# A change to a kernel

A Trainium2 kernel in raw Bass. Each change is traced through the code before it is run; then its result is given, and at the end why.

## The inputs

From the reference program:

~~~python
kernel_name = 'mk_adj_resnorm_d2_adj_r2_a623fd'
_drawn_inputs = setup_inputs
def setup_inputs(seed: int=0):
    np.random.seed(seed)
    _w = jnp.asarray
    def _rec_inputs():
        import jax
        import jax.numpy as jnp
        _gk = jax.random.key(seed)
        x = -0.000929 + 1 * jax.random.normal(jax.random.fold_in(_gk, 1), (8192, 64), jnp.float32)
        _a = jax.random.bernoulli(jax.random.fold_in(_gk, 2), 0.000488281, (8192, 8192))
        _a = jnp.logical_or(_a, jnp.swapaxes(_a, -1, -2))
        _a = jnp.logical_or(_a, jnp.eye(8192, dtype=bool))
        _af = _a.astype(jnp.float32)
        adj = _af
        return (x, adj)
    x, adj = _rec_inputs()
    def _L0_gnn_setup():
        import jax, jax.numpy as jnp
        import numpy as np
        N, D_IN, D_OUT = (8192, 64, 64)
        AVG_DEG = 32.0
        L2_EPS = 1e-12
        key = jax.random.key(seed)
        kx, ka, kw, kb = jax.random.split(key, 4)
        X = jax.random.normal(kx, (N, D_IN), dtype=jnp.float32)
        adj = (jax.random.uniform(ka, (N, N)) < AVG_DEG / N).astype(jnp.float32)
        bound = 1.0 / np.sqrt(2 * D_IN)
        W = jax.random.uniform(kw, (2 * D_IN, D_OUT), dtype=jnp.float32, minval=-bound, maxval=bound)
        b = jax.random.uniform(kb, (D_OUT,), dtype=jnp.float32, minval=-bound, maxval=bound)
        return {'X': X, 'adj': adj, 'W': W, 'b': b}
    _L0_gnn_all = _L0_gnn_setup()
    _L0_gnn_in = {k: v for k, v in _L0_gnn_all.items() if k in ('W', 'b')}
    del _L0_gnn_all
    def _L1_gnn_setup():
        import jax, jax.numpy as jnp
        import numpy as np
        N = 8192
        F = 64
        O = 64
        key = jax.random.key(seed)
        k1, k2, k3 = jax.random.split(key, 3)
        features = jax.random.normal(k1, (N, F), dtype=jnp.float32)
        adj = jax.random.uniform(k2, (N, N), dtype=jnp.float32)
        W = jax.random.normal(k3, (O, 2 * F), dtype=jnp.float32)
        return {'features': features, 'adj': adj, 'W': W}
    _L1_gnn_all = _L1_gnn_setup()
    _L1_gnn_in = {k: v for k, v in _L1_gnn_all.items() if k in ('W',)}
    del _L1_gnn_all
    return {'x': x, 'adj': adj, 'L0_gnn_W': _L0_gnn_in['W'], 'L0_gnn_b': _L0_gnn_in['b'], 'L1_gnn_W': _L1_gnn_in['W']}
def setup_inputs(seed=0):
    import zlib
    import numpy as np
    out = dict(_drawn_inputs(seed))
    spreads = {}
    factors = {'L0_gnn_b': 2.874}
    for name, (base, spread) in spreads.items():
        noise = np.random.default_rng([zlib.crc32(name.encode()), seed]).standard_normal(out[name].shape)
        drawn = base * np.exp(spread * noise) if base else spread * noise
        out[name] = jnp.asarray(drawn.astype(out[name].dtype))
    for name, factor in factors.items():
        out[name] = (out[name] * factor).astype(out[name].dtype)
    return out
~~~

## The kernel

This version passes the check below. Parts that the changes do not touch are left out, as marked.

~~~python
from contextlib import ExitStack
import concourse.bass as bass
from concourse import mybir
F32 = mybir.dt.float32
F16 = mybir.dt.float16
BF16 = mybir.dt.bfloat16
FP8 = mybir.dt.float8e4
U8 = mybir.dt.uint8
U16 = mybir.dt.uint16
U32 = mybir.dt.uint32
I32 = mybir.dt.int32
ALU = mybir.AluOpType
ACT = mybir.ActivationFunctionType
AX_X = mybir.AxisListType.X
N = 8192
F = 64
P = 128
NB = N // P
CH = 2048
NC = N // CH
CB = CH // P
R = 6
BR = 4
NE = NB // BR
START = [0, 12, 20, 28, 36, 44, 52]
LAG = 4
NQ = len(START)
W = 8
HP = 2 * F
XW = HP + 1
GW = HP + XW
PK = P // 8
PKW = PK // 4
TG = 8
NA = 4
NV = NB // TG
VR = 6
BIT4 = 0x40404040
EPS = 1e-5
XS = 2.0 ** 11
GS = 2.0 ** 7
CS = 2 * XS
XSQ_MAX, XSQ_MIN = 1000.0, 2.0 ** -14
W_MAX = 7.9
ROUND = 8388608.0
def low(q):
    return max(0, START[q] - LAG)
def seg(slot):
    return max(q for q in range(NQ) if START[q] <= slot)
def row_seg(n):
    return seg(min(n + 1, NB - 1))
TAIL = low(NQ - 1)
WIDTH = [W] * (NQ - 1) + [NB - TAIL]
ROWS = [START[s + 1] - 1 for s in range(NQ - 1)] + [NB]
BASE = [sum(ROWS[t] * WIDTH[t] * PKW for t in range(s)) for s in range(NQ + 1)]
def piece(slot):
    q = seg(slot)
    end = START[q + 1] if q + 1 < NQ else NB
    j, steps = slot - START[q], end - START[q]
    return j * ROWS[q - 1] // steps, (j + 1) * ROWS[q - 1] // steps
PIECE = max(piece(n)[1] - piece(n)[0] for n in range(START[1], NB))
def turn(slot):
    return slot - START[1]
class Links:
    def __init__(self, eng, sem):
        self.eng, self.sem, self.n = eng, sem, 0
    def __call__(self, ins):
        self.n += 1
        ins.then_inc(self.sem, 1)
        self.eng.wait_ge(self.sem, self.n)
class LoopLinks:
    def __init__(self, eng, sem, settle, base):
        self.eng, self.sem, self.settle, self.base, self.n = eng, sem, settle, base, 0
    def __call__(self, ins):
        self.n += 1
        ins.then_inc(self.sem, 1)
        value = self.base + self.n
        if not isinstance(value, int):
            self.eng.compute_val(value)
            self.settle(self.eng)
        self.eng.wait_ge(self.sem, value)
    def at(self, base):
        self.base, self.n = base, 0
def gnn_kernel(nc, x, adj, w0, b0, w1, out):
    ctx = ExitStack()
    with ctx:
        def sb(name, shape, dt):
            return ctx.enter_context(nc.sbuf_tensor(name, shape, dt))
        def ps(name, shape, dt):
            return ctx.enter_context(nc.psum_tensor(name, shape, dt))
        def sem(name):
            return ctx.enter_context(nc.semaphore(name))
# ... lines 93 to 96 left out
        store = sb("store", [P, BASE[NQ]], U32)
        u_sb = sb("u_sb", [P, PIECE * W, P], FP8)
        xh = sb("xh", [P, NB, GW + 1], F16)
        xl = sb("xl", [P, NB, 2 * F], F32)
        agg = sb("agg", [P, 2, BR, GW], F32)
# ... lines 102 to 114 left out
        bad = sb("bad", [P, 4], F32)
        bad_i = sb("bad_i", [1, 1], I32)
        ident = sb("ident", [P, P], F32)
        id8 = sb("id8", [P, P], FP8)
# ... lines 119 to 134 left out
        acc = xl[:, :, F:2 * F]
        g_hi, g_lo = (xh[:, :, i * F:(i + 1) * F] for i in range(2))
        x_hi, x_lo = (xh[:, :, HP + i * F:HP + (i + 1) * F] for i in range(2))
        scratch = store[:, BASE[NQ] - CB * F:BASE[NQ]].bitcast(F32).rearrange("p (b f) -> p b f", f=F)
        v_sb = a_in[:, :, :].rearrange("p c i -> p (c i)").bitcast(FP8).rearrange(
# ... lines 140 to 144 left out
        u_ps = ps("u_ps", [P, 2, 512], F32)
        c_ps = ps("c_ps", [P, BR, P], F32)
        z_ps = ps("z_ps", [P, BR, P], F32)
        v_ps = [t[:, :, :].rearrange("p a b -> p (a b)").rearrange("p (k f) -> p k f", f=HP)
                for t in (u_ps, p_ps, s_ps)]
        u_rows = v_ps[0]
        z_flat = z_ps[:, :, :].rearrange("p k i -> p (k i)")
        s_in = [sem(f"s_in{i}") for i in range(R)]
# ... lines 153 to 171 left out
        s_ups = sem("s_ups")
        s_uadd = sem("s_uadd")
        s_mean = sem("s_mean")
        s_catps = sem("s_catps")
# ... lines 176 to 194 left out
        s_o_dve = sem("s_o_dve")
        s_out = [sem(f"s_out{i}") for i in range(4)]
        s_bad = sem("s_bad")
        s_badps = sem("s_badps")
        s_flag = sem("s_flag")
        s_dve = sem("s_dve")
        s_pool = sem("s_pool")
# ... lines 202 to 205 left out
        def words(ap):
            return ap.rearrange("p b i -> p (b i)").bitcast(U32).rearrange("p (b w) -> p b w", w=P // 4)
        pk_w = pk[:, :, :].rearrange("p s i -> p (s i)").bitcast(U32).rearrange("p (s w) -> p s w", s=2)
        def stored(s, row, rows):
            w = WIDTH[s] * PKW
            return store[:, BASE[s] + row * w:BASE[s] + (row + rows) * w]
        def lows(n):
            return low(row_seg(n))
        agg_flat = agg[:, :, :, :].rearrange("p a k f -> p (a k f)")
        hs_flat = half_sum[:, :, :].rearrange("p n c -> p (n c)")
# ... lines 216 to 223 left out
        GQ = NB // BR
# ... lines 225 to 233 left out
        g_catps = sem("g_catps")
        g_catt = sem("g_catt")
        g_zps = sem("g_zps")
        g_z = sem("g_z")
        g_var = sem("g_var")
        g_root = sem("g_root")
        g_o = sem("g_o")
        g_out = sem("g_out")
        def count(eng, value):
            if not isinstance(value, int):
                eng.compute_val(value)
            return value
        def settle(eng):
            eng.wait_ge(s_const, 1)
        def if_bad(eng, general):
            eng.wait_ge(s_flag, 1)
            verdict = eng.value_load(bad_i[0:1, 0:1], min_val=0, max_val=P)
            with eng.If(verdict != 0):
                for i in range(4):
                    eng.wait_ge(s_out[i], 16 * NV // 4)
                general()
        block = ctx.enter_context(nc.Block())
        @block.sync
        def _(sp):
            for n in range(NB):
                for c in range(NC):
                    t = n * NC + c
                    if t >= R:
                        sp.wait_ge(s_e, t - R + 1)
                        sp.wait_ge(s_half, t - R + 1)
                    sp.dma_start(a_in[:, t % R, :], adj_v[n, :, c * CH:(c + 1) * CH]).then_inc(s_in[t % R], 16)
            for g in range(NV):
                if g < NA:
                    sp.wait_ge(s_o, g + 1)
                else:
                    sp.wait_ge(s_o_dve, g - NA + 1)
                sp.dma_start(out_g[g, :, :, :], o_sb[:, g % 4, :, :]).then_inc(s_out[g % 4], 16)
            for i in range(4):
                sp.wait_ge(s_out[i], 16 * NV // 4)
            def general_sp():
                sp.sem_inc(g_out, 16)
                for q in range(NC):
                    sp.dma_start(g_feat[:, q * CB:(q + 1) * CB, 0:F], x_v[:, q * CB:(q + 1) * CB, :]).then_inc(g_x, 16)
                for layer in range(2):
                    with sp.Fori(0, NB) as n:
                        for c in range(NC):
                            sp.wait_ge(g_tps, n * GQ + (layer * NB * GQ + 1))
                            sp.dma_start(a_in[:, c, :], adj_v[bass.ds(n, 1), :, c * CH:(c + 1) * CH]
                                         .rearrange("a p c -> (a p) c")).then_inc(g_in[c], 16)
                with sp.Fori(0, NE) as e:
                    sp.wait_ge(g_o, e + 1)
                    sp.dma_start(out_v[bass.ds(e, 1), :, :, :].rearrange("a p k f -> (a p) k f"),
                                 o_sb[:, 0, 0:BR, :]).then_inc(g_out, 16)
                sp.wait_ge(g_out, 16 * NE + 16)
            if_bad(sp, general_sp)
        @block.tensor
        def _(pe):
            def pack_chunk(n, c):
                pe.wait_ge(s_e, n * NC + c + 1)
                if c % 2 == 0 and n:
                    pe.wait_ge(s_pk, (n - 1) * 2 + c // 2 + 1)
                for b in range(CB):
                    at = ((c % 2) * CB + b) * PK
                    last = nc.tensor.matmul(p_ps[:, c // 2, at:at + PK], e8[:, c, b * P:(b + 1) * P],
                                            pow_bf[:, :], start=True, stop=True)
                last.then_inc(s_pps, 1)
            def sum_quarter(n, i):
                if i % 2 == 0:
                    pe.wait_ge(s_t, n * 2 + i // 2 + 1)
                if i == 0 and n >= 2:
                    pe.wait_ge(s_agg, n - 1)
                if n == 0:
                    pe.wait_ge(s_xlo, i + 1)
                for b in range(i * CB, (i + 1) * CB):
                    at = 0 if b < lows(n) else HP
                    last = nc.tensor.matmul(s_ps[:, n % 2, at:GW], t_sb[:, b, :], xh[:, b, at:GW],
                                            start=(b == 0), stop=False)
                if i == 3:
                    last = nc.tensor.matmul(s_ps[:, n % 2, HP:GW], id8[:, :], xh[:, n, HP:GW],
                                            start=False, stop=True)
                if i % 2:
                    last.then_inc(s_sum, 1)
            def catch_up(n, half_of):
                q, (r0, r1) = seg(n), piece(n)
                if half_of == 0:
                    pe.wait_ge(s_u, turn(n) + 1)
                    if turn(n):
                        pe.wait_ge(s_uadd, turn(n))
                half = (r1 - r0 + 1) // 2
                for r in (range(half), range(half, r1 - r0))[half_of]:
                    for b in range(W):
                        for part in range(2):
                            last = nc.tensor.matmul(u_rows[:, r, 0:F], u_sb[:, r * W + b, :],
                                                    xh[:, low(q - 1) + b, part * F:(part + 1) * F],
                                                    start=(b + part == 0), stop=(b + part == W))
                    if r == r1 - r0 - 1:
                        last.then_inc(s_ups, 1)
            def transpose_cat(e):
                pe.wait_ge(s_mean, e + 1)
                if e:
                    pe.wait_ge(s_ht, e)
                for k in range(BR):
                    last = nc.tensor.transpose(c_ps[:, k, :], xl[:, e * BR + k, :], ident[:, :])
                last.then_inc(s_catps, 1)
            def dense_products(src, w, bias):
                for k in range(BR):
                    last = nc.tensor.matmul(z_flat[:, k * F:(k + 1) * F], src[:, k, :], w[:, :],
                                            start=True, stop=not bias)
                    if bias:
                        last = nc.tensor.matmul(z_flat[:, k * F:(k + 1) * F], ones_f[0:1, :], b0_sb[0:1, :],
                                                start=False, stop=True)
                return last
            def dense(e):
                pe.wait_ge(s_catt, e + 1)
                if e:
                    pe.wait_ge(s_acc, e)
                if e == 0:
                    pe.wait_ge(s_b0, 1)
                nc.tensor.matmul(z_flat[:, 0:BR * F], ones_bf[:, :], b0_rows[:, :, :].rearrange("p k f -> p (k f)"),
                                 start=True, stop=False)
                for k in range(BR):
                    last = nc.tensor.matmul(z_flat[:, k * F:(k + 1) * F], cat_t[:, k, :], w0_sb[:, :],
                                            start=False, stop=(k == BR - 1))
                last.then_inc(s_zps, 1)
            def transpose_h(e):
                pe.wait_ge(s_hn, e + 1)
                for k in range(BR):
                    last = nc.tensor.transpose(c_ps[0:F, k, :], h_sb[:, k, :], ident[:, :])
                last.then_inc(s_htps, 1)
            def dense_h(e):
                pe.wait_ge(s_ht, e + 1)
                if e == 0:
                    pe.wait_ge(s_w2, 1)
                for k in range(BR):
                    last = nc.tensor.matmul(z_ps[:, k, :], h_t[:, k, :], w2_sb[:, :], start=True, stop=True)
                last.then_inc(s_gps, 1)
            def tail_sums(j):
                pe.wait_ge(s_v, j + 1)
                if j >= 3:
                    pe.wait_ge(s_vadd, j - 2)
                at = TAIL + (j // NV) * W
                for r in range(TG):
                    for b in range(W):
                        if j < NV:
                            last = nc.tensor.matmul(v_ps[j % 3][:, r, :], v_sb[:, j % VR, r * W + b, :],
                                                    xh[:, at + b, 0:HP], start=(b == 0), stop=(b == W - 1))
                            continue
                        for part in range(2):
                            last = nc.tensor.matmul(v_ps[j % 3][:, r, 0:F], v_sb[:, j % VR, r * W + b, :],
                                                    xh[:, at + b, part * F:(part + 1) * F],
                                                    start=(b + part == 0), stop=(b + part == W))
                last.then_inc(s_vps, 1)
            def general_pe():
                for t in (g_tps, g_use, g_catps):
                    pe.sem_inc(t, 1)
                for layer in range(2):
                    w, bias = ((w0_sb, True), (w1_sb, False))[layer]
                    def transpose_group(n, g):
                        if g % (GQ // NC) == 0:
                            pe.wait_ge(g_in[g * NC // GQ], n * 16 + (layer * NB + 1) * 16)
                        if g >= 2:
                            pe.wait_ge(g_tsb, n * GQ + (layer * NB * GQ + g))
                        for b in range(BR):
                            col = (g * BR + b) * P
                            last = nc.tensor.transpose(tf_ps[g % 2][:, b, :],
                                                       a_in[:, col // CH, col % CH:col % CH + P], ident[:, :])
                        last.then_inc(g_tps, 1)
                    pe.wait_ge(g_ready, layer * NE + 1)
                    with pe.Fori(0, NB) as n:
# ... lines 403 to 405 left out
                        for g in range(GQ):
# ... lines 407 to 409 left out
                            for b in range(BR):
                                last = nc.tensor.matmul(s_ps[:, 0, 0:F + 1], g_t[:, g % 2, b, :],
                                                        g_feat[:, g * BR + b, :],
                                                        start=(g == 0 and b == 0), stop=(g == GQ - 1 and b == BR - 1))
                            last.then_inc(g_use, 1)
                    with pe.Fori(0, NE) as e:
                        b = e + layer * NE
                        pe.wait_ge(g_cat, b + 1)
                        for k in range(BR):
                            last = nc.tensor.transpose(c_ps[:, k, :], cat[:, k, :], ident[:, :])
                        last.then_inc(g_catps, 1)
                        pe.wait_ge(g_catt, b + 1)
# ... lines 422 to 424 left out
            pe.wait_ge(s_w, 80)
            nc.tensor.transpose(c_ps[:, 0, 0:F], w1_raw[:, :], ident[0:F, 0:F])
            for i in range(2):
                last = nc.tensor.transpose(c_ps[0:F, 1 + i, 0:F], w1_raw[:, i * F:(i + 1) * F], ident[0:F, 0:F])
            last.then_inc(s_w1t, 1)
            pe.wait_ge(s_w1, 1)
            for n in range(NB):
# ... lines 432 to 434 left out
                for c in range(NC):
# ... lines 436 to 438 left out
                    if n == START[seg(n)] and n and c == 0:
                        pe.wait_ge(s_glo, low(seg(n)) // BR)
                    if n:
                        sum_quarter(n - 1, c)
# ... lines 443 to 451 left out
            pe.wait_ge(s_agg, NB)
            pe.wait_ge(s_uadd, NB - START[1])
            tail_sums(0)
            transpose_cat(e)
# ... lines 456 to 465 left out
            pe.wait_ge(s_glo, NE)
            for j in range(NV, 2 * NV):
                tail_sums(j)
                if j == NV + 4:
                    pe.wait_ge(s_bad, 1)
                    nc.tensor.matmul(c_ps[0:1, 0, 0:1], bad[:, 0:1], ones_f[:, 0:1], start=True,
                                     stop=True).then_inc(s_badps, 1)
            if_bad(pe, general_pe)
        @block.scalar
        def _(act):
# ... lines 476 to 481 left out
            def sum_codes(n, c):
                t = n * NC + c
                act.wait_ge(s_in[t % R], 16 * (t // R + 1))
                if t >= 2:
                    act.wait_ge(s_half, t - 1)
                nc.scalar.activation(junk[:, t % 2, :], halves[t % R], ACT.Copy, scale=1.0 / 128,
                                     accum_out=half_sum[:, n, c:c + 1]).then_inc(s_half, 1)
            def take_packed(n, h):
                act.wait_ge(s_pps, n * NC + 2 * h + 2)
                if n >= 2:
                    act.wait_ge(s_t, (n - 2) * 2 + h + 1)
                    act.wait_ge(s_store, n - 1)
                nc.scalar.copy(pk[:, n % 2, h * 512:(h + 1) * 512], p_ps[:, h, :]).then_inc(s_pk, 1)
            def take_sums(n):
                e, k = n // BR, n % BR
                act.wait_ge(s_sum, n * 2 + 2)
                if k == 0 and e >= 2:
                    act.wait_ge(s_acc, e - 1)
                at = 0 if lows(n) else HP
                nc.scalar.copy(agg[:, e % 2, k, at:GW], s_ps[:, n % 2, at:GW]).then_inc(s_agg, 1)
            def take_cat(e):
                act.wait_ge(s_catps, e + 1)
                if e:
                    act.wait_ge(s_zps, e)
                nc.scalar.copy(cat_t[:, :, :].rearrange("p k i -> p (k i)"),
                               c_ps[:, :, :].rearrange("p k i -> p (k i)")).then_inc(s_catt, 1)
            def take_z(e):
                act.wait_ge(s_zps, e + 1)
                if e:
                    act.wait_ge(s_hn, e)
                nc.scalar.activation(r_sb[:, :, :].rearrange("p k f -> p (k f)"), z_flat[:, 0:BR * F],
                                     ACT.Relu).then_inc(s_r, 1)
            def take_h(e):
                act.wait_ge(s_htps, e + 1)
                if e:
                    act.wait_ge(s_gps, e)
                nc.scalar.copy(h_t[:, :, :].rearrange("p k i -> p (k i)"),
                               c_ps[0:F, :, :].rearrange("p k i -> p (k i)")).then_inc(s_ht, 1)
            def take_g(e):
                act.wait_ge(s_gps, e + 1)
                nc.scalar.copy(g_hi[:, e * BR:(e + 1) * BR, :], z_ps[:, :, 0:F]).then_inc(s_ghi, 1)
            def split_x(q):
                act.wait_ge(s_x[q], 16)
                nc.scalar.activation(x_hi[:, q * CB:(q + 1) * CB, :], x_in[:, q * CB:(q + 1) * CB, :],
                                     ACT.Copy, scale=XS).then_inc(s_xhi, 1)
            def squares(g):
                act.wait_ge(s_vadd, NV + g + 1)
                if g >= 4:
                    act.wait_ge(s_fvar, g - 3)
                nc.scalar.activation(sqf[:, g % 4, :, :], acc[:, g * TG:(g + 1) * TG, :], ACT.Square
                                     ).then_inc(s_sq, 1)
            def finish(g):
                act.wait_ge(s_froot, g + 1)
                for k in range(TG):
                    n = g * TG + k
                    last = nc.scalar.activation(o_sb[:, g % 4, k, :], acc[:, n, :], ACT.Copy,
                                                scale=fvar[:, 1, n:n + 1])
                last.then_inc(s_o, 1)
            def general_act():
                act.sem_inc(g_tsb, 1)
                for layer in range(2):
# ... lines 543 to 550 left out
                    with act.Fori(0, NE) as e:
                        b = e + layer * NE
                        act.wait_ge(g_catps, b + 2)
                        nc.scalar.copy(cat_t[:, :, :], c_ps[:, :, :]).then_inc(g_catt, 1)
                        act.wait_ge(g_zps, b + 1)
                        nc.scalar.activation(r_sb[:, :, :].rearrange("p k i -> p (k i)"), z_flat[:, 0:BR * F],
                                             ACT.Copy if layer else ACT.Relu).then_inc(g_z, 1)
            act.wait_ge(s_w1t, 1)
            nc.scalar.copy(w1_sb[:, :], c_ps[:, 0, 0:F])
            nc.scalar.copy(w2_sb[:, 0:F], c_ps[0:F, 2, 0:F])
            nc.scalar.copy(w2_sb[:, F:2 * F], c_ps[0:F, 1, 0:F]).then_inc(s_w1, 1)
            for n in range(NB):
                e, k = n // BR - 1, n % BR
# ... lines 564 to 595 left out
            take_g(e)
            for g in range(NV - 1):
                squares(g)
                if 1 <= g <= NA:
                    finish(g - 1)
            if_bad(act, general_act)
        @block.vector
        def _(dve):
# ... lines 604 to 607 left out
            for g in range(6, -1, -1):
                link(nc.vector.scalar_tensor_tensor(out=pow_f[:, :], in0=pow_f[:, :], scalar=2.0,
                                                    in1=ident[:, g * PK:(g + 1) * PK], op0=ALU.mult, op1=ALU.add))
            nc.vector.tensor_scalar(id8[:, :], ident[:, :], 2.0, None, ALU.mult, saturate=False)
            nc.vector.tensor_copy(pow_bf[:, :], pow_f[:, :]).then_inc(s_pow, 1)
            link(nc.vector.memset(xh[:, :, 2 * HP:GW], XS))
            def split_x(q):
                dve.wait_ge(s_xhi, q + 1)
                cols = slice(q * CB, (q + 1) * CB)
                nc.vector.scalar_tensor_tensor(out=x_lo[:, cols, :], in0=x_in[:, cols, :], scalar=XS,
                                               in1=x_hi[:, cols, :], op0=ALU.mult,
                                               op1=ALU.subtract).then_inc(s_xlo, 1)
            def guard_x(q):
                cols = slice(q * CB, (q + 1) * CB)
                link(nc.vector.tensor_tensor(scratch, x_in[:, cols, :], x_in[:, cols, :], ALU.mult))
                link(nc.vector.tensor_reduce(xsq[:, cols], scratch, AX_X, ALU.add))
            def centre_w(w, rows, one):
                if one:
                    link(nc.vector.tensor_tensor(w[0:F, :], w[0:F, :], ident[0:F, 0:F], ALU.add))
                link(nc.vector.tensor_reduce(small[0:rows, 0, 0:1], w, AX_X, ALU.add))
                link(nc.vector.tensor_scalar(small[0:rows, 0, 0:1], small[0:rows, 0, 0:1], 1.0 / F, None, ALU.mult))
                link(nc.vector.tensor_tensor(w, w, small[0:rows, 0, 0:1].to_broadcast([rows, F]), ALU.subtract))
            def weights():
                dve.wait_ge(s_w1, 1)
                centre_w(w1_sb[:, :], P, True)
                centre_w(w2_sb[:, 0:F], F, False)
                centre_w(w2_sb[:, F:2 * F], F, True)
                link(nc.vector.memset(bad[:, 1:2], 0.0))
                link(nc.vector.tensor_tensor(q_sb[0:F, 0, :], w2_sb[:, 0:F], w2_sb[:, 0:F], ALU.mult))
                link(nc.vector.tensor_reduce(bad[0:F, 1:2], q_sb[0:F, 0, :], AX_X, ALU.max))
                link(nc.vector.tensor_scalar(w2_sb[:, 0:F], w2_sb[:, 0:F], GS, None, ALU.mult))
                nc.vector.tensor_scalar(w2_sb[:, F:2 * F], w2_sb[:, F:2 * F], 2 * GS / CS, None,
                                        ALU.mult).then_inc(s_w2, 1)
            def bias():
                link(nc.vector.memset(ones_bf[:, :], 1.0))
                link(nc.vector.tensor_copy(b0_rest[:, :], b0_sb[:, :]))
                link(nc.vector.memset(b0_sum[:, :], 0.0))
                for i in range(3):
                    link(nc.vector.tensor_copy(b0_part[:, :], b0_rest[:, :]))
                    link(nc.vector.tensor_copy(b0_one[:, :], b0_part[:, :]))
                    link(nc.vector.scalar_tensor_tensor(out=b0_sum[:, :], in0=b0_one[:, :], scalar=ident[0:3, i:i + 1],
                                                        in1=b0_sum[:, :], op0=ALU.mult, op1=ALU.add))
                    link(nc.vector.tensor_tensor(b0_rest[:, :], b0_rest[:, :], b0_one[:, :], ALU.subtract))
                nc.vector.tensor_copy(b0_rows[:, :, :], b0_sum[:, :].unsqueeze(1).to_broadcast([3, BR, F])
                                      ).then_inc(s_b0, 1)
            def compare(n, c):
                t = n * NC + c
                dve.wait_ge(s_in[t % R], 16 * (t // R + 1))
                if t >= NC:
                    dve.wait_ge(s_pps, t - NC + 1)
                nc.vector.tensor_scalar(e8[:, c, :], a_in[:, t % R, :], 1.0, None, ALU.is_equal,
                                        saturate=False).then_inc(s_e, 1)
            def unpack_planes(plane, src):
                for g in range(8):
                    op, by = (ALU.logical_shift_left, 6 - g) if g < 7 else (ALU.logical_shift_right, 1)
                    ins = nc.vector.tensor_scalar(plane(g), src, by, BIT4, op, ALU.bitwise_and)
                return ins
            def unpack(n, h):
                dve.wait_ge(s_pk, n * 2 + h + 1)
                if n:
                    dve.wait_ge(s_sum, (n - 1) * 2 + h + 1)
                half = slice(h * NB // 2, (h + 1) * NB // 2)
                dst = words(t_sb[:, half, :])
                unpack_planes(lambda g: dst[:, :, g * PKW:(g + 1) * PKW],
                              pk_w[:, n % 2, :].rearrange("p (b w) -> p b w", w=PKW)[:, half, :]).then_inc(s_t, 1)
            def unpack_piece(n):
                q, (r0, r1) = seg(n), piece(n)
                dve.wait_ge(s_store, r1)
                if turn(n):
                    dve.wait_ge(s_ups, turn(n))
                dst = words(u_sb[:, 0:(r1 - r0) * W, :])
                unpack_planes(lambda g: dst[:, :, g * PKW:(g + 1) * PKW],
                              stored(q - 1, r0, r1 - r0).rearrange("p (b w) -> p b w", w=PKW)).then_inc(s_u, 1)
            def add_piece(n):
                r0, r1 = piece(n)
                dve.wait_ge(s_ups, turn(n) + 1)
                dve.wait_ge(s_acc, (r1 - 1) // BR + 1)
                if turn(n):
                    dve.wait_ge(s_uadd, turn(n))
                rows = acc[:, r0:r1, :]
                nc.vector.tensor_tensor(rows, u_rows[:, 0:r1 - r0, 0:F], rows, ALU.add).then_inc(s_uadd, 1)
            def mean(e):
                rows = slice(e * BR, (e + 1) * BR)
                dve.wait_ge(s_agg, (e + 1) * BR)
                par = e % 2
                link(nc.vector.tensor_copy(dcol[:, rows], agg[:, par, :, 2 * HP:GW].rearrange("p k o -> p (k o)")))
                link(nc.vector.reciprocal(small[:, 0, :], dcol[:, rows]))
                link(nc.vector.tensor_tensor(s_sb[:, :, :], agg[:, par, :, HP:HP + F], agg[:, par, :, HP + F:2 * HP],
                                             ALU.add))
                nc.vector.tensor_tensor(acc[:, rows, :], s_sb[:, :, :], bc(small[:, 0, :], BR),
                                        ALU.mult).then_inc(s_mean, 1)
            def norm(e):
                dve.wait_ge(s_r, e + 1)
                for k in range(BR):
                    ins = nc.vector.scalar_tensor_tensor(out=q_sb[:, k, :], in0=r_sb[:, k, :], scalar=1.0,
                                                         in1=r_sb[:, k, :], op0=ALU.mult, op1=ALU.mult,
                                                         accum_out=small[:, 1, k:k + 1])
                link(ins)
                nc.vector.tensor_scalar(small[:, 1, :], small[:, 1, :], 1e-24, None, ALU.max).then_inc(s_var, 1)
            def residual(e):
                dve.wait_ge(s_root, e * 2 + 1)
                for k in range(BR):
                    ins = nc.vector.scalar_tensor_tensor(out=y_sb[:, k, :], in0=r_sb[:, k, :],
                                                         scalar=small[:, 2, k:k + 1], in1=x_in[:, e * BR + k, :],
                                                         op0=ALU.mult, op1=ALU.add, accum_out=small[:, 3, k:k + 1])
                link(ins)
                link(nc.vector.tensor_scalar(small[:, 4, :], small[:, 3, :], 1.0 / F, None, ALU.mult))
                for k in range(BR):
                    ins = nc.vector.scalar_tensor_tensor(out=q_sb[:, k, :], in0=y_sb[:, k, :],
                                                         scalar=small[:, 4, k:k + 1], in1=y_sb[:, k, :],
                                                         op0=ALU.subtract, op1=ALU.mult,
                                                         accum_out=small[:, 5, k:k + 1])
                link(ins)
                nc.vector.tensor_scalar(small[:, 5, :], small[:, 5, :], 1.0 / F, EPS, ALU.mult,
                                        ALU.add).then_inc(s_var, 1)
            def normalise(e):
                dve.wait_ge(s_root, e * 2 + 2)
                if e:
                    dve.wait_ge(s_htps, e)
                for k in range(BR):
                    ins = nc.vector.tensor_scalar(h_sb[:, k, :], y_sb[:, k, :], small[:, 4, k:k + 1],
                                                  small[:, 6, k:k + 1], ALU.subtract, ALU.mult)
                ins.then_inc(s_hn, 1)
            def low_part(e):
                rows = slice(e * BR, (e + 1) * BR)
                dve.wait_ge(s_ghi, e + 1)
                nc.vector.tensor_tensor(g_lo[:, rows, :], z_ps[:, :, 0:F], g_hi[:, rows, :],
                                        ALU.subtract).then_inc(s_glo, 1)
            def begin_acc(e):
                par = e % 2
                known = [k for k in range(BR) if lows(e * BR + k)]
                if known:
                    ks = slice(known[0], BR)
                    link(nc.vector.tensor_tensor(s_sb[:, ks, :], agg[:, par, ks, 0:F], agg[:, par, ks, F:HP], ALU.add))
                for k in range(BR):
                    n = e * BR + k
                    if k in known:
                        ins = nc.vector.scalar_tensor_tensor(out=acc[:, n, :], in0=z_ps[:, k, F:2 * F],
                                                             scalar=dcol[:, n:n + 1], in1=s_sb[:, k, :],
                                                             op0=ALU.mult, op1=ALU.add)
                    else:
                        ins = nc.vector.tensor_scalar(acc[:, n, :], z_ps[:, k, F:2 * F], dcol[:, n:n + 1], None,
                                                      ALU.mult)
                ins.then_inc(s_acc, 1)
            def unpack_tail(j):
                g, i = j % NV, j // NV
                if j >= VR:
                    dve.wait_ge(s_vps, j - VR + 1)
                dst = v_sb[:, j % VR, :, :].rearrange("p b i -> p (b i)").bitcast(U32).rearrange(
                    "p (r b w) -> p r b w", r=TG, w=P // 4)
                src = stored(NQ - 1, g * TG, TG).rearrange("p (r b w) -> p r b w", r=TG, w=PKW)
                unpack_planes(lambda t: dst[:, :, :, t * PKW:(t + 1) * PKW],
                              src[:, :, i * W:(i + 1) * W, :]).then_inc(s_v, 1)
            def add_tail(j):
                dve.wait_ge(s_vps, j + 1)
                if j >= NV:
                    dve.wait_ge(s_vadd, j)
                rows = acc[:, (j % NV) * TG:(j % NV + 1) * TG, :]
                ins = nc.vector.tensor_tensor(rows, v_ps[j % 3][:, :, 0:F], rows, ALU.add)
                if j < NV:
                    link(ins)
                    ins = nc.vector.tensor_tensor(rows, v_ps[j % 3][:, :, F:HP], rows, ALU.add)
                ins.then_inc(s_vadd, 1)
            def variance(g):
                rows = slice(g * TG, (g + 1) * TG)
                dve.wait_ge(s_sq, g + 1)
                link(nc.vector.tensor_reduce(fvar[:, 1, rows], sqf[:, g % 4, :, :], AX_X, ALU.add))
                nc.vector.scalar_tensor_tensor(out=fvar[:, 1, rows], in0=fvar[:, 1, rows], scalar=1.0 / F,
                                               in1=fvar[:, 0, rows], op0=ALU.mult, op1=ALU.add).then_inc(s_fvar, 1)
            def last_variance():
                rows = slice(NB - TG, NB)
                dve.wait_ge(s_vadd, 2 * NV)
                dve.wait_ge(s_fvar, NV - 4)
                for n in range(NB - TG, NB):
                    ins = nc.vector.scalar_tensor_tensor(out=sqf[:, (NV - 1) % 4, n % TG, :], in0=acc[:, n, :], scalar=1.0,
                                                         in1=acc[:, n, :], op0=ALU.mult, op1=ALU.mult,
                                                         accum_out=fvar[:, 1, n:n + 1])
                link(ins)
                nc.vector.scalar_tensor_tensor(out=fvar[:, 1, rows], in0=fvar[:, 1, rows], scalar=1.0 / F,
                                               in1=fvar[:, 0, rows], op0=ALU.mult, op1=ALU.add).then_inc(s_fvar, 1)
            def scale_rows(g):
                rows = slice(g * TG, (g + 1) * TG)
                dve.wait_ge(s_froot, g + 1)
                dve.wait_ge(s_out[g % 4], 16)
                nc.vector.tensor_tensor(o_sb[:, g % 4, :, :], acc[:, rows, :], bc(fvar[:, 1, rows], TG),
                                        ALU.mult).then_inc(s_o_dve, 1)
            def verdict():
                dve.wait_ge(s_half, NB * NC)
                tmp = u_sb[:, :, :].rearrange("p b i -> p (b i)").bitcast(F32)
                r_hs, sums, want = tmp[:, 0:NB * NC], tmp[:, NB * NC:NB * NC + NB], tmp[:, NB * NC + NB:NB * NC + 2 * NB]
                link(nc.vector.tensor_scalar(r_hs, hs_flat, ROUND, None, ALU.add))
                link(nc.vector.tensor_scalar(r_hs, r_hs, ROUND, None, ALU.subtract))
                link(nc.vector.tensor_tensor(r_hs, r_hs, hs_flat, ALU.not_equal))
                link(nc.vector.tensor_reduce(bad[:, 0:1], r_hs, AX_X, ALU.max))
                link(nc.vector.tensor_reduce(sums, half_sum[:, :, :], AX_X, ALU.add))
                link(nc.vector.tensor_scalar(want, dcol[:, :], 1.0 / CS, -1.0, ALU.mult, ALU.add))
                link(nc.vector.scalar_tensor_tensor(out=sums, in0=want, scalar=127.0, in1=sums, op0=ALU.mult,
                                                    op1=ALU.not_equal))
                link(nc.vector.tensor_reduce(bad[:, 2:3], sums, AX_X, ALU.max))
                link(nc.vector.tensor_scalar(sums, xsq[:, :], XSQ_MAX, None, ALU.is_gt))
                link(nc.vector.tensor_scalar(want, xsq[:, :], XSQ_MIN, None, ALU.is_lt))
                link(nc.vector.tensor_tensor(sums, sums, want, ALU.max))
                link(nc.vector.tensor_reduce(bad[:, 3:4], sums, AX_X, ALU.max))
                link(nc.vector.tensor_scalar(bad[:, 1:2], bad[:, 1:2], W_MAX * W_MAX, None, ALU.is_gt))
                link(nc.vector.tensor_reduce(sums[:, 0:1], bad[:, :], AX_X, ALU.max))
                nc.vector.tensor_copy(bad[:, 0:1], sums[:, 0:1]).then_inc(s_bad, 1)
            for n in range(NB):
                e, k = n // BR - 1, n % BR
                compare(n, 0)
                if n:
                    unpack(n - 1, 0)
                if e >= 0 and k == 3:
                    normalise(e)
                if n > START[1]:
                    add_piece(n - 1)
                compare(n, 1)
                if n == 0:
                    split_x(0)
                if n >= START[1]:
                    unpack_piece(n)
                if e >= 0 and k == 2:
# ... lines 829 to 857 left out
            dve.wait_ge(s_store, NB)
            unpack_tail(0)
            unpack_tail(1)
            mean(e)
            unpack_tail(2)
            unpack_tail(3)
            add_tail(0)
            unpack_tail(4)
            norm(e)
            add_tail(1)
            unpack_tail(5)
            residual(e)
            add_tail(2)
            normalise(e)
            unpack_tail(6)
            add_tail(3)
            unpack_tail(7)
            add_tail(4)
            low_part(e)
            begin_acc(e)
            add_tail(5)
            unpack_tail(8)
            add_tail(6)
            unpack_tail(9)
            dve.wait_ge(s_acc, NE)
            add_tail(7)
            link(nc.vector.tensor_scalar(fvar[:, 0, :], dcol[:, :], 2 * GS / CS, None, ALU.mult))
            link(nc.vector.scalar_tensor_tensor(out=fvar[:, 0, :], in0=fvar[:, 0, :], scalar=EPS, in1=fvar[:, 0, :],
                                                op0=ALU.mult, op1=ALU.mult))
            unpack_tail(10)
            unpack_tail(11)
            verdict()
            for g in range(NV):
                if g >= 4:
                    variance(g - 1)
                if g >= NA + 2:
                    scale_rows(g - 2)
                add_tail(NV + g)
                if g < 4:
                    unpack_tail(g + 12)
                if 1 <= g < 4:
                    variance(g - 1)
            last_variance()
            scale_rows(NV - 2)
            scale_rows(NV - 1)
            dve.wait_ge(s_badps, 1)
            nc.vector.tensor_copy(bad_i[0:1, 0:1], c_ps[0:1, 0, 0:1]).then_inc(s_flag, 1)
            def general_dve():
                MEAN1, FINISH1, FINISH2 = 5, 9, 5
                gl = LoopLinks(dve, s_dve, settle, link.n)
                gb = link.n
                sm = g_small
                def mean1_steps(total, deg, rows, scale):
                    gl(nc.vector.tensor_scalar(degp1[:, bass.ds(rows, BR)], deg, scale, 1.0, ALU.mult, ALU.add))
                    gl(nc.vector.reciprocal(rdeg2[:, bass.ds(rows, BR)], degp1[:, bass.ds(rows, BR)]))
                    gl(nc.vector.tensor_scalar(sm[:, 1, :], degp1[:, bass.ds(rows, BR)], 1.0, None, ALU.max))
                    gl(nc.vector.reciprocal(sm[:, 2, :], sm[:, 1, :]))
                    gl(nc.vector.scalar_tensor_tensor(out=nsum[:, :, :], in0=total, scalar=scale,
                                                      in1=cat[:, :, 0:F], op0=ALU.mult, op1=ALU.add))
                    return nc.vector.tensor_tensor(cat[:, :, F:2 * F], nsum[:, :, :], bc(sm[:, 2, :], BR), ALU.mult)
                def centre(src):
                    gl(nc.vector.tensor_reduce(sm[:, 5, :], src, AX_X, ALU.add))
                    gl(nc.vector.tensor_scalar(sm[:, 5, :], sm[:, 5, :], 1.0 / F, None, ALU.mult))
                    gl(nc.vector.tensor_tensor(y_sb[:, :, :], src, bc(sm[:, 5, :], BR), ALU.subtract))
                def variances(y):
                    gl(nc.vector.tensor_tensor(q_sb[:, :, :], y, y, ALU.mult))
                    gl(nc.vector.tensor_reduce(sm[:, 6, :], q_sb[:, :, :], AX_X, ALU.add))
                    nc.vector.tensor_scalar(sm[:, 6, :], sm[:, 6, :], 1.0 / F, EPS, ALU.mult,
                                            ALU.add).then_inc(g_var, 1)
                dve.sem_inc(g_took, 1)
                dve.wait_ge(g_x, 16 * NC)
                nc.vector.memset(g_feat[:, :, F:F + 1], 1.0).then_inc(g_ready, 1)
                for layer in range(2):
                    with dve.Fori(0, NB) as n:
                        this = count(dve, (n + (layer * NB + 1)) * GQ + 1)
                        settle(dve)
                        dve.wait_ge(g_use, this)
                        nc.vector.tensor_copy(g_agg[:, bass.ds(n, 1), :].rearrange("p a f -> p (a f)"),
                                              s_ps[:, 0, 0:F + 1]).then_inc(g_took, 1)
                    dve.wait_ge(g_took, (layer + 1) * NB + 1)
                    with dve.Fori(0, NE) as e:
                        b = e + layer * NE
                        per = MEAN1 + FINISH1 if layer == 0 else FINISH2
                        gl.at(e * (per + 1) + gb)
# ... lines 942 to 955 left out
                        if layer == 0:
                            gl(nc.vector.tensor_tensor(q_sb[:, :, :], r_sb[:, :, :], r_sb[:, :, :], ALU.mult))
                            gl(nc.vector.tensor_reduce(sm[:, 3, :], q_sb[:, :, :], AX_X, ALU.add))
                            nc.vector.tensor_scalar(sm[:, 3, :], sm[:, 3, :], 1e-24, None, ALU.max).then_inc(g_var, 1)
                            dve.wait_ge(g_root, e * 2 + 1)
                            gl(nc.vector.tensor_tensor(y_sb[:, :, :], r_sb[:, :, :], bc(sm[:, 4, :], BR), ALU.mult))
                            gl(nc.vector.tensor_tensor(r_sb[:, :, :], y_sb[:, :, :], cat[:, :, 0:F], ALU.add))
                            centre(r_sb[:, :, :])
                            variances(y_sb[:, :, :])
# ... lines 965 to 980 left out
        def _(pool):
            link = Links(pool, s_pool)
            link(nc.gpsimd.memset(ident[:, :], 0.0))
            nc.gpsimd.memset(ones_f[:, :], 1.0)
            link(nc.gpsimd.memset(minus_half[:, :], -0.5))
            nc.gpsimd.affine_select(out=ident[:, :], in_=ident[:, :], compare_op=ALU.not_equal, fill=1.0,
                                    base=0, pattern=[[-1, P]], channel_multiplier=1).then_inc(s_const, 1)
            for q in range(NC):
                pool.dma_start(x_in[:, q * CB:(q + 1) * CB, :], x_v[:, q * CB:(q + 1) * CB, :]).then_inc(s_x[q], 16)
            def root(i, e):
                pool.wait_ge(s_var, e * 2 + i + 1)
                src, dst = ((1, 2), (5, 6))[i]
                nc.gpsimd.tensor_tensor(small[:, dst, :], small[:, src, :], minus_half[:, 0:BR],
                                        ALU.pow).then_inc(s_root, 1)
            def keep(n):
                pool.wait_ge(s_pk, n * 2 + 2)
                for s in range(row_seg(n), NQ):
                    at = low(s) * PKW
                    ins = nc.gpsimd.tensor_copy(stored(s, n, 1), pk_w[:, n % 2, at:at + WIDTH[s] * PKW])
                ins.then_inc(s_store, 1)
            def final_root(g):
                pool.wait_ge(s_fvar, g + 1)
                rows = slice(g * TG, (g + 1) * TG)
                nc.gpsimd.tensor_tensor(fvar[:, 1, rows], fvar[:, 1, rows], minus_half[:, :],
                                        ALU.pow).then_inc(s_froot, 1)
            def general_pool():
                def g_root_step(i, value):
                    pool.wait_ge(g_var, value)
                    src, dst = ((3, 4), (6, 7))[i]
                    nc.gpsimd.tensor_tensor(g_small[:, dst, :], g_small[:, src, :], minus_half[:, 0:BR],
                                            ALU.pow).then_inc(g_root, 1)
                with pool.Fori(0, NE) as e:
                    g_root_step(0, e * 2 + 1)
                    g_root_step(1, e * 2 + 2)
                with pool.Fori(0, NE) as e:
                    g_root_step(1, e + (2 * NE + 1))
            for n in range(NB):
                e, k = n // BR - 1, n % BR
                if e >= 0 and k == 2:
                    root(0, e)
                if n:
                    keep(n - 1)
                if e >= 0 and k == 2:
                    root(1, e)
            keep(NB - 1)
            root(0, NE - 1)
            root(1, NE - 1)
            for g in range(NV):
                final_root(g)
            if_bad(pool, general_pool)
def kernel(**inputs):
# ... lines 1032 to 1037 left out
    for name in ("x", "adj", "L0_gnn_W", "L0_gnn_b", "L1_gnn_W"):
        a = _np.ascontiguousarray(inputs[name])
        arrays[f"in_{name}"] = a
        args.append(nc.dram_tensor(f"in_{name}", a.shape, _mybir.dt.from_np(a.dtype), kind="ExternalInput").ap())
    res = nc.dram_tensor("out_h", (N, F), _mybir.dt.float32, kind="ExternalOutput").ap()
# ... lines 1043 to 1046 left out
~~~

## The check

Each version is built for the chip and then run in the instruction-level simulator with its race detector on. The run must end, and the outputs must be finite and agree with the reference within bounds. A version can fail by a data race, a semaphore race, a deadlock, NaN or inf, wrong values, a read of memory that it has not written, or a refusal by the build. The simulator fills memory that was never written with NaN and refuses most reads of bytes that still belong to an earlier tile.

## Change 1, to the kernel above

~~~diff
--- before.py
+++ after.py
@@ -32,7 +32,8 @@
 PK = P // 8
 PKW = PK // 4
 TG = 8
-NA = 4
+NA = 2
+PAIRS = 40
 NV = NB // TG
 VR = 6
 BIT4 = 0x40404040
@@ -268,8 +269,6 @@
                 else:
                     sp.wait_ge(s_o_dve, g - NA + 1)
                 sp.dma_start(out_g[g, :, :, :], o_sb[:, g % 4, :, :]).then_inc(s_out[g % 4], 16)
-            for i in range(4):
-                sp.wait_ge(s_out[i], 16 * NV // 4)
             def general_sp():
                 sp.sem_inc(g_out, 16)
                 for q in range(NC):
@@ -286,6 +285,8 @@
                                  o_sb[:, 0, 0:BR, :]).then_inc(g_out, 16)
                 sp.wait_ge(g_out, 16 * NE + 16)
             if_bad(sp, general_sp)
+            for i in range(4):
+                sp.wait_ge(s_out[i], 16 * NV // 4)
         @block.tensor
         def _(pe):
             def pack_chunk(n, c):
@@ -322,6 +323,10 @@
                 half = (r1 - r0 + 1) // 2
                 for r in (range(half), range(half, r1 - r0))[half_of]:
                     for b in range(W):
+                        if n >= PAIRS:
+                            last = nc.tensor.matmul(u_rows[:, r, :], u_sb[:, r * W + b, :],
+                                                    xh[:, low(q - 1) + b, 0:HP], start=(b == 0), stop=(b == W - 1))
+                            continue
                         for part in range(2):
                             last = nc.tensor.matmul(u_rows[:, r, 0:F], u_sb[:, r * W + b, :],
                                                     xh[:, low(q - 1) + b, part * F:(part + 1) * F],
@@ -685,7 +690,11 @@
                 if turn(n):
                     dve.wait_ge(s_uadd, turn(n))
                 rows = acc[:, r0:r1, :]
-                nc.vector.tensor_tensor(rows, u_rows[:, 0:r1 - r0, 0:F], rows, ALU.add).then_inc(s_uadd, 1)
+                ins = nc.vector.tensor_tensor(rows, u_rows[:, 0:r1 - r0, 0:F], rows, ALU.add)
+                if n >= PAIRS:
+                    link(ins)
+                    ins = nc.vector.tensor_tensor(rows, u_rows[:, 0:r1 - r0, F:HP], rows, ALU.add)
+                ins.then_inc(s_uadd, 1)
             def mean(e):
                 rows = slice(e * BR, (e + 1) * BR)
                 dve.wait_ge(s_agg, (e + 1) * BR)
@@ -892,6 +901,9 @@
                     variance(g - 1)
                 if g >= NA + 2:
                     scale_rows(g - 2)
+                if g == NV - 1:
+                    dve.wait_ge(s_badps, 1)
+                    nc.vector.tensor_copy(bad_i[0:1, 0:1], c_ps[0:1, 0, 0:1]).then_inc(s_flag, 1)
                 add_tail(NV + g)
                 if g < 4:
                     unpack_tail(g + 12)
@@ -900,8 +912,6 @@
             last_variance()
             scale_rows(NV - 2)
             scale_rows(NV - 1)
-            dve.wait_ge(s_badps, 1)
-            nc.vector.tensor_copy(bad_i[0:1, 0:1], c_ps[0:1, 0, 0:1]).then_inc(s_flag, 1)
             def general_dve():
                 MEAN1, FINISH1, FINISH2 = 5, 9, 5
                 gl = LoopLinks(dve, s_dve, settle, link.n)
~~~

### Trace

1. The hunks in order.
 - Constants: `NA` goes from 4 to 2, and `PAIRS = 40` is new. `NA` is read by the SP store loop, the ACT `finish` loop and the DVE `scale_rows` condition.
 - SP: the four final waits on `s_out[i]` move from before `if_bad(sp, general_sp)` to after it.
 - PE `catch_up`: for `n >= PAIRS`, one 128-column matmul into `u_rows[:, r, :]` (PSUM `u_ps`) replaces two 64-column ones.
 - DVE `add_piece`: for `n >= PAIRS`, two adds into `acc` with a `link` between, and `s_uadd` on the second.
 - DVE end loop: the wait on `s_badps`, the read of `c_ps` and the increment of `s_flag` go in at `g == NV - 1`.
 - DVE end: that same pair is removed after `scale_rows(NV - 1)`.

2. Constants. `NB = 64` and `TG = 8`, so `NV = 8`. Output groups are 0..7, and the slot of `o_sb` is `g % 4`. Each slot serves two groups, so `s_out[i]` ends at 32, which equals `16 * NV // 4`.

3. Who produces each group now? On ACT, `if 1 <= g <= NA: finish(g - 1)` gives `finish(0)` and `finish(1)`, so `s_o` reaches 2. On DVE, `if g >= NA + 2: scale_rows(g - 2)` gives g=4 -> group 2, g=5 -> 3, g=6 -> 4, g=7 -> 5, and the tail adds 6 and 7. Every group 0..7 is produced once. SP takes groups 0 and 1 on `s_o >= 1, 2` and groups 2..7 on `s_o_dve >= g - NA + 1`, which is 1..6. The counts match.

4. Does the slot guard in `scale_rows` fit the new groups? It is unchanged: `dve.wait_ge(s_froot, g + 1)` then `dve.wait_ge(s_out[g % 4], 16)`. Before, its groups were 4..7, and slot `g % 4` had been stored once as group 0..3, so 16 would arrive. Now the first call is `scale_rows(2)`, which waits for `s_out[2] >= 16`.
 The increments of `s_out[2]` come from the SP line `sp.dma_start(out_g[g, ...], o_sb[:, g % 4, :, :]).then_inc(s_out[g % 4], 16)`, for g=2 and g=6. For g=2, SP first executes `sp.wait_ge(s_o_dve, g - NA + 1)`, which is `s_o_dve >= 1`. The only increment of `s_o_dve` is the last line of `scale_rows`, after its wait on `s_out[2]`.
 By hand: SP stores group 0 after `s_o >= 1` (`s_out[0]` = 16), then group 1 after `s_o >= 2` (`s_out[1]` = 16), then stops with `s_o_dve` at 0. DVE at g=4 runs `variance(3)`, passes `s_froot >= 3`, and stops with `s_out[2]` at 0. Each waits on the other.

5. Can anything else raise `s_out[2]` or `s_o_dve`? The `if_bad` helper only waits on `s_out`, with 32 per slot, and two stores per slot fill that exactly. The printed general paths use `g_out` and `g_o`, and they lie behind `s_flag`. Parts of `general_act`, `general_dve`, `general_pe` and `kernel` are left out, but the general paths cannot start before `s_flag`, whose increment now sits at g=7, behind the stuck call. The cycle stands.

6. Do both sides reach it without an earlier stop? `variance(2)` runs at g=3 after `add_tail(11)`, needing `s_sq >= 3`. ACT `squares(2)` needs `s_vadd >= 11`, given by `add_tail(10)` at g=2. `final_root(2)` follows `s_fvar >= 3`. ACT `finish(0)` and `finish(1)` need `s_froot` 1 and 2 only. So DVE passes its `s_froot` wait and reaches the `s_out[2]` wait on every schedule.

7. Wide `catch_up`: is the PSUM shape legal? `u_rows` is `u_ps` (2 x 512 fp32) seen as 8 rows of `HP = 128` columns. A row takes 512 bytes, four rows fill a 2 KiB bank, and none crosses a bank. Pieces: for n=40 in segment 4 (slots 36..43), `ROWS[3] = 35`, j=4, rows 17..21, so 4 rows. For n=63, j=11 of 12 over 51 rows gives 46..51, so 5 rows. All fit in 8.
 The moving operand `xh[:, ..., 0:HP]` holds `g_hi` and `g_lo` side by side. They are FP16 as before, written by `take_g` and `low_part`, and PE waits `s_glo >= low(seg(n)) // BR` at segment starts. At segment 4, low is 32, so `s_glo >= 8` covers blocks 0..31, and the blocks read are `low(3)` = 24..31.

8. Accumulation: `start=(b == 0)` to `stop=(b == W - 1)` closes each row's group before the next row begins. The Trainium skill's PSUM page says a first matmul clears bits, not data, over the bank, so finished rows keep their sums. Columns F..127 of each row are written at b=0 before `add_piece` reads them. This closes.

9. `add_piece`: the first add is linked by `s_dve`, so the second reads the updated `acc`. The same `n >= PAIRS` test holds on both engines, since `add_piece(n)` receives the slot itself. The last piece, n=63, is covered by PE's `s_uadd` wait of `NB - START[1]` = 52 before `tail_sums(0)` reuses `u_ps`. The next `catch_up` waits `s_uadd >= turn(n)`, now signalled by the second add, and the link completes the first read earlier. No race appears.

10. The moved verdict: PE posts `s_badps` after `tail_sums(12)`, which needs `s_v >= 13` and `s_vadd >= 10`. Both are met well before g=7, where the copy stands. `s_bad` comes from `verdict()` ahead of the loop. The move alone makes no cycle.

11. Moved SP waits: the general path still waits 32 on every `s_out` inside `if_bad`, and the ordinary path waits after it. Neither loses the end-of-run wait.

12. Weighing: the matmul widening and both moves hold. The certain fault is the first-use wait in `scale_rows(2)`: DVE needs a store from slot 2 that SP will issue only after `scale_rows(2)` finishes. It depends on no timing. The forecast is a deadlock in the end loop at g=4, with SP, DVE and then everything waiting on `s_flag` left waiting.

Verdict before the run: it deadlocks (chance of passing: 2 in 100).

### Result

The version deadlocked.

~~~text
DeadlockException: Deadlock detected!
simulate(): machine quiescent with 45 timeline(s) still parked — deadlock:
  core 0 I-13777: parked on SemWait { wait: SyncWait { sync_type: semaphore, id: 146, ant_name: Some("s_vadd"), wait_mode: sem_ge_imm, wait_value: Some(13), wait_reg: None }, receive_overhead_ns: 29 }
  core 0 I-13794:
~~~

## Trying a fix

Step 4 found this fault. The message's `s_vadd` value 13 is wanted by `squares(4)` on ACT and `tail_sums(15)` on PE; both need `add_tail(12)`, which stands behind the stuck `scale_rows(2)` at g=4. Which of them is I-13777 the cut text leaves open.

~~~diff
--- before.py
+++ after.py
@@ -798,5 +798,6 @@
                 rows = slice(g * TG, (g + 1) * TG)
                 dve.wait_ge(s_froot, g + 1)
-                dve.wait_ge(s_out[g % 4], 16)
+                if g >= 4:
+                    dve.wait_ge(s_out[g % 4], 16)
                 nc.vector.tensor_tensor(o_sb[:, g % 4, :, :], acc[:, rows, :], bc(fvar[:, 1, rows], TG),
                                         ALU.mult).then_inc(s_o_dve, 1)
~~~

Groups 2 and 3 write `o_sb` slots 2 and 3 for the first time, so they need no earlier store; groups 4 to 7 still wait for the store of groups 0 to 3. `s_o_dve` then reaches 6 and each `s_out` 32. The remaining risk is a second fault that the deadlock hid, in the early `s_flag` or in a left-out use of `o_sb`. The wide matmuls ran before the stop. Chance of passing: 90 in 100.

The patched version passed the check.

The run confirms that the stop is gone and that no second fault shows behind it in the simulator; the patched version was not run on a chip. The patch cures the fault: slots 2 and 3 await no store on first use, and the wait before each reuse stays. It gives up no part of the change. Putting `NA` back to 4 would also remove the stop, at the cost of that part.

## Why change 1 failed

The rule comes from the code: a wait is met only if something can raise its semaphore without first passing that wait. In the passing kernel, `NA = 4` meant that `scale_rows` began with group 4. The first store from each slot was then one of ACT's groups 0 to 3, which needs no earlier `scale_rows`. A chip would hang too (not run), since the waits are in the program itself.

The trace in hindsight. Step 4 decided it, and step 6 showed that DVE gets there.

Step 12 is false in "everything waiting on `s_flag` left waiting". No engine has reached that wait: by the printed loops, ACT stands in `squares(4)`, PE in `tail_sums(15)`, Pool at `s_fvar >= 5` in `final_root(4)`, and SP at `s_o_dve >= 1`.

The patched version keeps the wide `catch_up`, the second add and both moves, and it passed, so the run bears out what steps 7 to 11 conclude for the simulator, though it tested no hunk alone; nothing there settles the chip. The result does not show that the general path ran, so what step 11 says of that path rests on the printed code. Step 5 named left-out general paths but rested on the printed `s_flag` gate.

To carry over. When a change hands more output groups to another engine, recheck each buffer-reuse wait in that engine's code for the first use of each slot: it must not wait for a store that can follow only its own write.
